# A change to a kernel

A Trainium2 kernel in raw Bass. Each change is traced through the code before it is run; then its result is given, and at the end why.

## The inputs

From the reference program:

~~~python
kernel_name = 'mk_decoder_postln_d1_seqx_r4_4ed880'
~~~

The reference program's inputs, by name, type and shape:

~~~text
x: float32 [4, 512, 512]
ctx_2048: float32 [4, 512, 512]
L0_attn_Wqkv: float32 [512, 1536]
L0_attn_bqkv: float32 [1536]
L0_attn_Wo: float32 [512, 512]
L0_attn_bo: float32 [512]
L0_xattn_w: float32 [512]
L0_xattn_u: float32 [512]
L0_ffn_gate_w: int32 [2048, 512]
L0_ffn_gate_scale: float32 [2048]
L0_ffn_up_w: int32 [2048, 512]
L0_ffn_up_scale: float32 [2048]
L0_ffn_down_w: int32 [512, 2048]
L0_ffn_down_scale: float32 [512]
~~~

## The kernel

This version passes the check below. Parts that the changes do not touch are left out, as marked.

~~~python
from contextlib import ExitStack
import concourse.bass as bass
from concourse import mybir
ALU = mybir.AluOpType
ACT = mybir.ActivationFunctionType
F32 = mybir.dt.float32
F16 = mybir.dt.float16
BF16 = mybir.dt.bfloat16
B, S, D, NH, HD, I = 4, 512, 512, 16, 32, 2048
P = 128
T = S // P
NG = B * T
NHG = 4 * NG
IT = I // P
WS = 64.0
SC = 1.0 / (float(HD) ** 0.5 * WS * WS)
EPS = 1e-5
# ... lines 18 to 24 left out
PARTS = ((0, 0, 128), (1, 512, 128), (2, 128, 128), (3, 640, 128), (4, 1024, 512), (5, 256, 128), (6, 768, 128),
         (5, 384, 128), (6, 896, 128))
PART_OF = {("q", 0): 0, ("k", 0): 1, ("q", 1): 2, ("k", 1): 3, ("v", 0): 4, ("q", 2): 5, ("k", 2): 6, ("q", 3): 7,
           ("k", 3): 8}
SBANK, TBANK, GBANK = (0, 1, 2), (3, 4), (5, 6, 7)
CONSTS = ("ident", "mask", "cnt", "clip", "some", "lt", "bv")
CONSTS2 = ("bo", "wc", "uc", "gs", "us")
WARM = 10
OHS = 6
SEVEN = (3,)
PAIRS = IT // 2
SIGNAL = {"snap1": "snap", "snap5": "snap", "snap6": "snap", "c11": "summed", "c12": "summed", "c22": "summed"}
PART_READ = {1: 1, 2: 0, 3: 0, 4: 3, 5: 1, 6: 2, 7: 2}
EARLY = 4
W_SPLIT = (7, 8, 9, 15)
V0_AT = (0, 9)
QK_AT = {2: (8, 17), 3: (10, 27), 4: (40, 51), 5: (57, 63), 6: (67, 75), 7: (80, 87), 8: (105, 113), 9: (124, 131),
         10: (136, 144), 11: (146, 151), 12: (166, 175), 13: (173, 195), 14: (194, 202), 15: (212, 228)}
V_AT = {1: (50, 59, 59, 82), 2: (117, 125, 133, 140), 3: (179, 193, 197, 204)}
WO_AT = {0: (87, 96, 100, 104), 1: (153, 155, 156, 167), 2: (203, 212, 216, 225)}
EARLY_AT = (245, 256)
FIN_AT = {0: (3, 0, 10), 1: (3, 1, 13), 2: (2, 0, 11), 3: (2, 0, 11), 4: (2, 1, 3), 5: (1, 0, 2), 6: (3, 1, 15),
          7: (4, 2, 10), 8: (3, 0, 14), 9: (4, 2, 5), 10: (1, 0, 7), 11: (4, 0, 7), 12: (3, 3, 6), 13: (3, 12, 15),
          14: (4, 2, 13)}
LAST_AT = (5, 5, 6)
WAIT = {'high': 1, 'low': 1, 'vtake': 1, 'r1': 2, 'norm': 4, 'exp': 4, 'eb': 0, 't1': 0, 't3': 0, 'oh': 2, 'ol': 2,
        'ek': 1, 'scan_q': 3, 'scan_p': 6, 'divide': 8, 'r2': 2, 'x2h': 1, 'x2l': 2, 'expand': 0}
WAIT_IN = {'r1': 6, 'norm': 1, 'ek': 0, 'scan_q': 1, 'scan_p': 1, 'divide': 2, 'r2': 0, 'x2h': 1, 'x2l': 2}
PIECE_AT = {'load_second': 43, 'small': 102, 'split_wo': 46, 'load_ds': 228}
WU_AT = (53, 74, 79, 119)
WU_ZERO = (85, 85, 135, 142)
WG_AT = (202, 212, 214, 215)
WG_ZERO = (226, 233, 241, 244)
REST_AT = (23, 46, 100, 80)
BO_AT = (34, 98, 129, 197)
XLOAD = {1: (3, 10, 21, 32), 2: (46, 69, 77, 87), 3: (133, 141, 154, 155)}
XSPLIT = {1: (17, 23, 37, 41), 2: (82, 85, 89, 97), 3: (152, 154, 158, 162)}
WKV_AT = {(0, 0): 111, (0, 1): 123, (0, 2): 133, (0, 3): 143, (1, 0): 191, (1, 1): 209, (1, 2): 262, (1, 3): 264,
          (2, 0): 267, (2, 1): 272, (2, 2): 275, (2, 3): 277, (3, 0): 289, (3, 1): 294, (3, 2): 296, (3, 3): 301}
YT_AT = {0: (156, 164, 174, 183), 1: (270, 270, 270, 270), 2: (284, 285, 286, 287), 3: (306, 306, 310, 310)}
X2_AT = {0: (225, 228, 230, 233), 1: (272, 272, 272, 272), 2: (290, 291, 294, 294), 3: (313, 313, 313, 313)}
WO_IN = (8, 8, 12, 13)
ZERO_IN = (5, 7, 7, 7, 8, 9, 10, 10, 12, 14, 14, 14, 14, 14, 14, 14)
WS_AT = {1: (284, 291), 2: (289, 301), 3: (307, 307), 4: (304, 306)}
WS_POOL = (0, 0, 0, 0)
HFB_POOL = (0, 0, 0, 0)
XLO_POOL = (0, 0, 0, 0)
KEYS = (0, 0, 0, 0)
TURN = ((4, 6, 5), (3, 4, 6), (3, 6, 5), (3, 4, 4))
OH_POOL = (0, 0, 0, 1, 1, 1, 0, 0, 0, 0, 1, 0, 0, 1, 0, 0)
XH_POOL = (0, 1, 1, 0)
COPIES = (5, 2, 0, 4, 1, 1, 0, 0, 0, 0, 0, 2, 0, 0, 0, 1)
class Timetable:
    def __init__(self):
        self.order, self.slot, self.held_back, self.place = [], 0, [], {}
        self.bank, self.before, self.unfinished = {}, {}, set()
# ... lines 81 to 86 left out
    def late(self, slots, task):
        self.held_back.append((self.slot + slots, task))
        self.held_back.sort(key=lambda x: x[0])
# ... lines 90 to 96 left out
    def unit(self, *piece, pool=None):
        pool = pool or self.pool
        def emptied(k):
            last = self.owner[k]
            never = (2 if last in self.unfinished else 1) << 30
            return (self.place.get(EMPTIED[last[0]](*last[1:]), never) if last else -1, self.turns[k])
# ... lines 103 to 113 left out
EMPTIED = {
# ... lines 115 to 117 left out
    "sv": lambda n: ("t1", n),
    "spread": lambda n, which: ("t3", n) if which else ("eb", n),
    "wo": lambda b, t: ("r1", b, t),
    "bvo": lambda: ("bo",),
    "x1t": lambda b, c: ("ek", b, c),
    "yt": lambda b, t: ("r2", b, t),
    "x2t": lambda b, c: ("xf" if b in SEVEN else "x2l", b, c),
# ... lines 125 to 134 left out
def timetable():
    tt = Timetable()
    add, late, tick = tt.add, tt.late, tt.tick
    def wait(what):
        return (WAIT_IN if tt.pool is ALL else WAIT)[what]
    def qk_units(n):
        def part(kind, p):
# ... lines 142 to 145 left out
            if p == 2:
                tt.unfinished.discard(("qk", n, kind))
                late(WAIT["high"], lambda: add("high", n, kind))
                late(WAIT["low"], lambda: low(kind))
        def low(kind):
# ... lines 151 to 154 left out
            if kind == "k" and n < 2:
                late(0, lambda: add("stack", n))
        return [lambda kind=kind, p=p: part(kind, p) for kind in "qk" for p in range(3)]
    def v_units(b):
        def part(t, p):
# ... lines 160 to 163 left out
            if p == 2:
                tt.unfinished.discard(("v", b, t))
                late(WAIT["vtake"], lambda: add("vtake", b, t))
        return [lambda t=t, p=p: part(t, p) for t in range(T) for p in range(3)]
    def wo_units(b):
        def part(t, p):
# ... lines 170 to 174 left out
            if p == 2:
                tt.unfinished.discard(("wo", b, t))
                late(wait("r1"), lambda: residual(t))
        def residual(t):
            add("r1", b, t)
            if t == T - 1:
                add("rstd", 0, b, 0, T)
                late(wait("norm"), lambda: add("norm", 0, b, 0, T))
# ... lines 183 to 188 left out
    def weigh(H, i):
        add("weigh", H, i)
        late(WAIT["exp"], lambda: add("exp", H, i))
    def turn(H, item):
# ... lines 193 to 195 left out
        late(0, lambda: add("et2" if on_dve(H, item) else "et", H, item))
    def spread(n, which):
        tt.unit("spread", n, which)
        add("spread", n, which)
        if which == 0:
            add("widen", n)
            late(WAIT["eb"], lambda: add("eb", n))
    def normed(n):
        def first():
            add("t1", n)
            add("t2", n)
        tt.unfinished.discard(("pv", n))
        late(WAIT["t1"], first)
        return lambda: (late(WAIT["t3"], lambda: add("t3", n)), late(WAIT["oh"], lambda: add("oh", n)),
                        late(WAIT["ol"], lambda: add("ol", n)))
    def wkv(b, c):
        def ek():
            if b or c:
                tt.flush(("divide", *divmod(T * b + c - 1, T), T - 1))
            add("ek", b, c)
        tt.flush(("norm", 0, b, 0, T))
        tt.unit("x1t", b, c)
        add("x1t", b, c)
        late(wait("ek"), ek)
        late(wait("scan_q"), lambda: add("scan_q", b, c))
        late(wait("scan_p"), lambda: add("scan_p", b, c))
        for k in range(T):
            late(wait("divide") + k, lambda k=k: add("divide", b, c, k))
    def yt(b, t):
        def residual():
            add("r2", b, t)
            if t == T - 1:
                add("rstd", 1, b, 0, T)
                late(wait("norm"), lambda: add("norm", 1, b, 0, T))
                if b < 2:
                    add("load_ct", 2 * b + 1)
        tt.flush(("divide", b, T - 1, T - 1))
        tt.unit("yt", b, t)
        add("yt", b, t)
        late(wait("r2"), residual)
    def x2t(b, c):
        tt.flush(("norm", 1, b, 0, T))
        tt.unit("x2t", b, c)
        add("x2t", b, c)
        if b in SEVEN:
            late(wait("x2h"), lambda: quarters(b, c))
            return
        late(wait("x2h"), lambda: add("x2h", b, c))
        late(wait("x2l"), lambda: add("x2l", b, c))
# ... lines 245 to 253 left out
    def gu_parts(b, it, pools):
        def part(p):
            name = "gate" if p < 2 else "up"
            if it == 0 and p == 0:
                tt.flush(("x2l", b, T - 1))
# ... lines 259 to 298 left out
            else:
                add("c22", b, m)
        for it in (2 * m, 2 * m + 1):
            add("silu", b, it)
        for it in (2 * m - 2, 2 * m - 1) if m else ():
            add("hh", b, it)
            add("hl", b, it)
        for it in (2 * m, 2 * m + 1):
            add("hfb", b, it)
    def fourth(b, m):
        if m < 0:
            return
        tt.unfinished.discard(("sa", b, m))
        add("p", b, m, 4)
        for it in (2 * m, 2 * m + 1):
            add("hfa", b, it)
    def seven_last(b):
        fourth(b, PAIRS - 1)
        for it in (IT - 2, IT - 1):
            add("hh", b, it)
            add("hl", b, it)
    def y(b, t):
        tt.unit("y", b, t)
        add("y", b, t)
        add("yd", b, t)
        add("r3", b, t)
        add("rstd", 2, b, t, t + 1)
        late(1, lambda: last(b, t))
    def y_quarters():
        for q in range(4):
            tt.unit("y_cut", q)
            add("y_cut", q)
            add("yd_cut", q)
            add("r3_cut", q)
        add("aggr_cut")
        add("rstd", 2, B - 1, T - 1, T)
        late(1, lambda: last(B - 1, T - 1))
    def last(b, t):
        add("norm", 2, b, t, t + 1)
        add("out", b, t)
    add("loads")
    add("split_x", 0, 0)
    add("split_w", 0)
    for k in (1, 2, 3):
        add("split_x", 0, k)
    add("split_w", 1)
    add("scale_bqk")
    first, second, vs0 = qk_units(0), qk_units(1), v_units(0)
    for u in first[:3]:
        u()
    add("split_w", 2)
    add("split_w", 3)
    tick()
    for u in first[3:]:
        u()
# ... lines 354 to 381 left out
    def split_wo():
# ... lines 383 to 385 left out
        late(1, lambda: (add("bo"), add("load_ct", 0)))
# ... lines 387 to 405 left out
    for k in range(T):
# ... lines 407 to 410 left out
        for b in range(B):
            at(YT_AT[b][k], lambda b=b, k=k: yt(b, k))
            at(X2_AT[b][k], lambda b=b, k=k: x2t(b, k))
        for b in range(1, B):
            piece(XLOAD[b][k], "load_x", b, k)
            piece(XSPLIT[b][k], "split_x", b, k)
    for b in range(B):
# ... lines 418 to 444 left out
    for n in range(NG):
# ... lines 446 to 460 left out
        late(WAIT["expand"], lambda n=n: add("expand", n))
# ... lines 462 to 468 left out
    def finish_last(it):
        if it == LAST_AT[0]:
            tt.unit("pv", NG - 1)
            add("pv", NG - 1)
        if it == LAST_AT[1]:
            spread(NG - 1, 0)
            tt.unit("sv", NG - 1)
            add("sv", NG - 1)
        if it == max(LAST_AT[:2]):
            rest[NG - 1] = normed(NG - 1)
            add("load_ct", 2)
        if it == LAST_AT[2]:
            spread(NG - 1, 1)
            rest[NG - 1]()
    wo3 = wo_units(B - 1)
# ... lines 484 to 488 left out
    for b in range(B):
# ... lines 490 to 502 left out
        for t in range(T):
            if (b, t) == (B - 1, T - 1):
# ... lines 505 to 516 left out
    def wait_ge(self, sem, value):
        if self.had.get(id(sem), 0) < value:
            self.had[id(sem)] = value
            self.e.wait_ge(sem, value)
def decoder_layer(nc, xT, x, ctxT, wqkv, bqk, bv, wo, bo, wcol, ucol, gateT, gsc, upT, usc, downT, dsc,
                  cmask, ccnt, clt, out):
    with ExitStack() as ctx:
        build(nc, ctx, xT, x, ctxT, wqkv, bqk, bv, wo, bo, wcol, ucol, gateT, gsc, upT, usc, downT, dsc,
              cmask, ccnt, clt, out)
def build(nc, ctx, xT, x, ctxT, wqkv, bqk, bv, wo, bo, wcol, ucol, gateT, gsc, upT, usc, downT, dsc,
          cmask, ccnt, clt, out):
    def sb(stack, name, shape, dt):
        return stack.enter_context(nc.sbuf_tensor(name, shape, dt))
    with ExitStack() as a:
        STG2 = sb(a, "stg2", [P, T, 512], F32)
    wu = sb(ctx, "wu", [P, T, I], F16)
    woh, wol = sb(ctx, "woh", [P, T, D], F16), sb(ctx, "wol", [P, T, D], F16)
    X = [sb(ctx, f"x{b}", [P, T, D], F32) for b in range(B)]
    CT = sb(ctx, "ct", [P, T, S], F32)
    EK, EKV = (sb(ctx, n, [P, S], F32) for n in ("ek", "ekv"))
    EK2S = [sb(ctx, f"ek2_{k}", [P, S], F32) for k in (0, 1)]
    G2, C2 = (sb(ctx, n, [P, IT], F32) for n in ("g2", "c2"))
    PS, QS_ = sb(ctx, "ps", [P, S + 1], F32), sb(ctx, "qs_", [P, S + 1], F32)
    MASK, IDENT = sb(ctx, "mask", [P, S], F32), sb(ctx, "ident", [P, P], F32)
    LT = sb(ctx, "lt", [P, P], F32)
    SUF = sb(ctx, "suf", [P, 2], F32)
    CNT, SOME = sb(ctx, "cnt", [P, 16], F32), sb(ctx, "some", [P, 16], F32)
    CLIP = sb(ctx, "clip", [P, T], F32)
    BO = sb(ctx, "bo", [P, D], F32)
    DS = BO
    BQK, BV = sb(ctx, "bqk", [P, 8], F32), sb(ctx, "bv", [P, T], F32)
# ... lines 548 to 558 stand in the diff
        QS, KS = sb(a, "qs", [P, 2, 4, S], F16), sb(a, "ks", [P, 2, 4, S], F16)
        XT = sb(a, "xt", [P, 2, S], F32)
        xh, xl = sb(a, "xh", [P, T, S], F16), sb(a, "xl", [P, T, S], F16)
        HILO = {"q": sb(a, "qhl", [P, 2, S], F16), "k": sb(a, "khl", [P, 2, S], F16)}
        VV = sb(a, "v", [P, 2, T, D], F32)
        EE = sb(a, "ee", [P, 7 * 1280], F32)
        WIDE, EB = (sb(a, n, [P, S], F32) for n in ("wide", "eb"))
        oh, ol = sb(a, "oh", [P, OHS, S], F16), sb(a, "ol", [P, OHS, S], F16)
    with ExitStack() as f:
        wg = sb(f, "wg", [P, T, I], F16)
        RING01 = sb(f, "ring01", [P, 4, S], F32)
        wd = sb(f, "wd", [P, IT, D], F16)
        x2h, x2l = sb(f, "x2h", [P, 2, T, S], F16), sb(f, "x2l", [P, 2, T, S], F16)
        HS = [(sb(f, f"hh{it}", [P, S], BF16), sb(f, f"hl{it}", [P, S], F16)) for it in range(IT)]
        S2A = sb(f, "s2a", [P, I], F16)
        SNAP1 = sb(f, "snap1", [P, S], F32)
        sb(f, "pad1", [P, 256], F32)
        CT2 = sb(f, "ct2", [P, T, S], F32)
        RING2 = sb(f, "ring2", [P, 2, S], F32)
        YS = sb(f, "ys", [P, 2, D], F32)
        S1A, S1B, S2B = (sb(f, n, [P, I], F16) for n in ("s1a", "s1b", "s2b"))
    CTS = [CT, CT, CT2, CT]
    RINGS = [(RING01[:, 0, :], RING01[:, 1, :]), (RING01[:, 2, :], RING01[:, 3, :]), (RING2[:, 0, :], RING2[:, 1, :])]
    X0H = X[0][:].bitcast(F16).rearrange("p t n -> p (t n)")
    WSUM = {1: (S1A[:], S1B[:]), 2: (S2A[:], S2B[:]), 3: tuple(w[:].rearrange("p k n -> p (k n)") for w in (woh, wol)),
            4: (X0H[:, 0:I], X0H[:, I:2 * I])}
    XE = {2: CT2[:].bitcast(F16).rearrange("p t n -> p (t n)"), 3: X[1][:].bitcast(F16).rearrange("p t n -> p (t n)")}
# ... lines 586 to 592 left out
    PSB = ctx.enter_context(nc.psum_tensor("psb", [P, 8, 512], F32))
    SCR = nc.dram_tensor("parts", (NG, 2, 2, P, S), F16).ap()
# ... lines 595 to 602 left out
    bank, before = tt.bank, tt.before
    sems = {}
    def sem(name):
        if name not in sems:
            sems[name] = ctx.enter_context(nc.semaphore("s_" + name))
        return sems[name]
    count, done = {}, {}
    for name, *a in tt.order:
# ... lines 611 to 615 left out
        done[(name, *a)] = count[key]
    def by(name, *a):
        return sem(SIGNAL.get(name, name)), done[(name, *a)]
# ... lines 619 to 628 left out
    def by_ws(j, kk):
        return sem(f"ws{j}"), done["ws", j, kk]
    def by_norm(kind, b, t):
        return sem(f"norm{kind}"), 4 * b + t + 1
# ... lines 633 to 640 left out
    def by_emptied(unit):
        last = before[unit]
        return by(*EMPTIED[last[0]](*last[1:])) if last else None
# ... lines 644 to 651 left out
    def token_part(b, k):
        s, extra = b % 2, XE[b]
        if k < 2:
            cut = slice(2, 4) if k == 0 else slice(0, 2)
            return RING01[:, cut, :], x2h[:, s, cut, :], x2l[:, s, cut, :]
# ... lines 657 to 660 left out
    def moving(b, j, kk, low):
        s, xt = b % 2, x2l if low else x2h
# ... lines 663 to 682 left out
        kind, g = [key for key, q in PART_OF.items() if q == p][0]
# ... lines 684 to 690 left out
    def weight_sum(e, q, j, kk):
        a, c, op = {1: (wu[:, kk, :], wu[:, 2 + kk, :], ALU.add), 2: (WSUM[1][kk], wg[:, kk, :], ALU.subtract),
                    3: (wg[:, kk, :], wu[:, kk, :], ALU.subtract),
                    4: (wg[:, 2 + kk, :], WSUM[2][kk], ALU.subtract)}[j]
        q.wait_ge(*by("wo", B - 1, T - 1))
        if j == 4:
            q.wait_ge(sem("out0"), 16 * T)
        if j in (2, 4):
            q.wait_ge(*by_ws(j // 2, kk))
        e.tensor_tensor(WSUM[j][kk], a, c, op).then_inc(sem(f"ws{j}"), 1)
    def x_part_low(e, q, b, k):
        src, high, dst = token_part(b, k)
        q.wait_ge(*by("xhi", b, k))
        e.tensor_tensor(dst, src, high, ALU.subtract).then_inc(sem("xlo"), 1)
    def hf_half(e, q, b, it, first):
        m, k = divmod(it, 2)
        cut = slice(0, HALF_S) if first else slice(HALF_S, S)
        at = pair(b, m)[:, k, cut]
        q.wait_ge(*by("silu", b, it))
        if first:
            q.wait_ge(*by_p(b, m, 4))
            up = PSB[:, bank["sa", b, m], k * HALF_S:(k + 1) * HALF_S]
        else:
            q.wait_ge(*by("c22", b, m))
            up = SNAP5[m % 2][:, k * HALF_S:(k + 1) * HALF_S]
        e.scalar_tensor_tensor(out=at, in0=at, scalar=C2[:, it:it + 1], in1=up, op0=ALU.mult,
                               op1=ALU.mult).then_inc(sem("hfa" if first else "hfb"), 1)
    block = ctx.enter_context(nc.Block())
    @block.tensor
    def _(e):
        pe = Waiting(e)
        def emptied(unit):
            if before[unit]:
                pe.wait_ge(*by_emptied(unit))
        def qk(n, kind, p):
            b, g = divmod(n, T)
            c0 = P * "qk".index(kind)
            bk = bank["qk", n, kind]
            if p == 0:
                emptied(("qk", n, kind))
                pe.wait_ge(sem("wh"), done["split_w", PART_OF[kind, g]])
            elif p == 1:
                pe.wait_ge(*by("split_w", PART_OF[kind, g]))
            wt, xt = ((WQK[g][0], xh), (WQK[g][1], xh), (WQK[g][0], xl))[p]
            for k in range(T):
                if p == 0:
                    pe.wait_ge(*by("split_x", b, k))
                elif p == 2:
                    pe.wait_ge(*by_split_x(b, k))
                mm = e.matmul(PSB[:, bk, :], wt[:, k, c0:c0 + P], xt[:, k, :], start=(p == 0 and k == 0),
                              stop=(p == 2 and k == T - 1))
            if p == 2:
                mm.then_inc(sem("qk"), 1)
        def v(b, t, p):
            bk = bank["v", b, t]
            if p == 0:
                emptied(("v", b, t))
                pe.wait_ge(sem("wh"), done["split_w", PART_OF["v", 0]])
# ... lines 749 to 819 left out
        def bias():
# ... lines 821 to 831 left out
        def gate_up(name, b, it, half):
            bk, wt, s = bank[name, b, it], wg if name == "gate" else wu, b % 2
            if half == 0:
                emptied((name, b, it))
                pe.wait_ge(*by("x2h", b, T - 1))
                pe.wait_ge(*by("x2l", b, T - 1))
                pe.wait_ge(*by_zero("wg", T - 1))
                pe.wait_ge(*by_zero("wu", T - 1))
            for k in (2 * half, 2 * half + 1):
                for xt in (x2h, x2l):
                    mm = e.matmul(PSB[:, bk, :], wt[:, k, it * P:(it + 1) * P], xt[:, s, k, :],
                                  start=(k == 0 and xt is x2h), stop=(k == T - 1 and xt is x2l))
            if half:
# ... lines 845 to 870 left out
        def y_cut(q):
            bk, cut, b, rows = bank["y_cut", q], slice(q * P, (q + 1) * P), B - 1, slice((T - 1) * P, T * P)
# ... lines 873 to 894 left out
        for name, *a in tt.order:
# ... lines 896 to 911 left out
            elif name == "bvo":
                bias()
            elif name == "x1t":
# ... lines 915 to 917 left out
                flip("x1t", b, c, lambda t: X[b][:, t, c * P:(c + 1) * P])
# ... lines 919 to 923 left out
            elif name == "x2t":
# ... lines 925 to 927 left out
                flip("x2t", b, c, lambda t: X[b][:, t, c * P:(c + 1) * P])
# ... lines 929 to 937 left out
    def _(e):
# ... lines 939 to 945 left out
        def split_w(p):
            c, a0, width = PARTS[p]
            act.wait_ge(sem(f"w{c}"), 16)
            e.activation(split_to(p, 0), split_from(p), ACT.Copy, scale=WS).then_inc(sem("wh"), 1)
        def high(n, kind):
# ... lines 951 to 955 left out
            e.activation(HILO[kind][:, 0, :], PSB[:, bank["qk", n, kind], :], ACT.Identity,
                         bias=col).then_inc(sem("high"), 1)
        def vtake(b, t):
# ... lines 959 to 962 left out
            e.activation(VV[:, b % 2, t, :], PSB[:, bank["v", b, t], :], ACT.Copy,
                         scale=1.0 / WS).then_inc(sem("vtake"), 1)
        def exp(H, i):
# ... lines 966 to 968 left out
            e.activation(dst, dst, ACT.Exp, bias=NM[:, n % 4, col:col + 1], scale=-1.0,
# ... lines 970 to 980 left out
        def emx(n):
            act.wait_ge(*by("weigh", 4 * n + 3, 0))
            act.wait_ge(sem("nt"), 1)
            e.activation(EM[:, n % 4, :], NM[:, n % 4, :], ACT.Exp, bias=NT[:, 0:1]).then_inc(sem("emx"), 1)
        def eb(n):
            act.wait_ge(sem("spread0"), n + 1)
            if n:
                act.wait_ge(*by("ol", n - 1))
            e.activation(EB[:], PSB[:, bank["spread", n, 0], :], ACT.Copy).then_inc(sem("eb"), 1)
        def o_high(n):
            act.wait_ge(*by("t3", n))
            if n >= OHS:
                act.wait_ge(*by("wo", (n - OHS) // T, T - 1))
            e.activation(oh[:, n % OHS, :], EB[:], ACT.Copy).then_inc(sem("oh"), 1)
        def ek(b, c):
            z = T * b + c
            act.wait_ge(*by("x1t", b, c))
            act.wait_ge(sem("small"), 6)
            if z:
                act.wait_ge(sem("scan_q"), z)
                act.wait_ge(sem("ekv"), z)
            src = PSB[:, bank["x1t", b, c], :]
            e.activation(EK[:], src, ACT.Exp, bias=NMU[:, c:c + 1]).then_inc(sem("ek1"), 1)
            if z >= 2:
                act.wait_ge(sem("y2"), z - 1)
            e.activation(EK2S[z % 2][:], src, ACT.Exp, bias=MU2[:, c:c + 1]).then_inc(sem("ek"), 1)
        def x2_high(b, c):
            act.wait_ge(*by("x2t", b, c))
            if b >= 2:
                act.wait_ge(*by("up", b - 2, IT - 1))
            if b == 0:
                act.wait_ge(*by("qk", NG - 1, "k"))
                act.wait_ge(*by("v", B - 1, T - 1))
            elif b == 1:
                act.wait_ge(*by_put(NG - 1, "q"))
                act.wait_ge(*by_put(NG - 1, "k"))
            e.activation(x2h[:, b % 2, c, :], PSB[:, bank["x2t", b, c], :], ACT.Copy, scale=WS).then_inc(sem("x2h"), 1)
        def x_full(b, c):
            act.wait_ge(*by("x2t", b, c))
            act.wait_ge(*by("hl", b - 1, IT - 1))
            e.activation(RING01[:, c, :], PSB[:, bank["x2t", b, c], :], ACT.Copy, scale=WS).then_inc(sem("xf"), 1)
        def x_part_high(b, k):
            src, dst, _ = token_part(b, k)
            act.wait_ge(*by("xf", b, T - 1))
            if k:
                act.wait_ge(*by("xt", b, k))
            if k < 2:
                act.wait_ge(*by_gate_up(b - 2))
            elif b == 2:
                act.wait_ge(*by("yt", b, T - 1))
            else:
                act.wait_ge(sem("out1"), 16 * T)
# ... lines 1033 to 1056 left out
        def silu(b, it):
# ... lines 1058 to 1060 left out
            e.activation(pair(b, m)[:, k, :], pair(b, m)[:, k, :], ACT.Silu, scale=G2[:, it:it + 1]).then_inc(sem("silu"), 1)
# ... lines 1062 to 1066 left out
        def th(b, it):
# ... lines 1068 to 1071 left out
            if early(b, it):
                e.activation(ring(b, it)[0], PSB[:, bank["gate", b, it], :], ACT.Tanh,
                             scale=GT[:, it:it + 1]).then_inc(sem("th"), 1)
            else:
                e.activation(ring(b, it)[0], PSB[:, bank["gate", b, it], :], ACT.Silu,
                             scale=G2[:, it:it + 1]).then_inc(sem("th"), 1)
        def hh(b, it):
# ... lines 1079 to 1081 left out
            elif it >= 4:
                act.wait_ge(*by("pv", NG - 1))
                act.wait_ge(*by("sv", NG - 1))
            e.activation(HS[it][0][:], ring(b, it)[1], ACT.Copy).then_inc(sem("hh"), 1)
        def zero(name, k):
            dst = WF[name][0]
            act.wait_ge(sem(f"{name}_in{k * T // dst.shape[1]}"), 16)
            act.wait_ge(sem("zp"), 1)
            e.activation(dst[:, k, :], dst[:, k, :], ACT.Identity, bias=ZP[:, 0:1]).then_inc(sem("zero_" + name), 1)
        for name, *a in tt.order:
            if name == "split_x" and not XH_POOL[a[0]]:
                split_x(*a)
            elif name == "split_w":
                split_w(*a)
            elif name == "high":
                high(*a)
            elif name == "stack" and a[0] == 0:
                act.wait_ge(*by_put(0, "k"))
                for r in range(4):
                    e.dma_start(*stacked(0, "k", r)).then_inc(sem("stackk0"), 16)
            elif name == "vtake":
                vtake(*a)
            elif name == "exp":
                exp(*a)
            elif name == "et":
                et(*a)
            elif name == "emx":
                emx(*a)
            elif name == "eb":
                eb(*a)
            elif name == "oh" and not OH_POOL[a[0]]:
                o_high(*a)
            elif name == "split_wo":
                act.wait_ge(sem("wo_in"), 16)
                e.activation(woh[:], CT[:], ACT.Copy, scale=WS).then_inc(sem("woh"), 1)
            elif name == "small":
                act.wait_ge(*by_consts2())
                e.activation(EW[:], WC[:], ACT.Exp).then_inc(sem("ew"), 1)
            elif name == "ek":
                ek(*a)
            elif name == "x2h":
                x2_high(*a)
            elif name == "th":
                th(*a)
            elif name == "xf":
                x_full(*a)
            elif name == "xhi":
                x_part_high(*a)
            elif name in ("snap1", "snap5", "snap6"):
                snap(*a, int(name[-1]))
            elif name == "silu":
                silu(*a)
            elif name == "hh" and a[0] in SEVEN:
                hh_seven(*a)
            elif name == "hh":
                hh(*a)
            elif name == "zero" and a[0] == "wd":
                zero(*a)
    @block.vector
    def _(e):
        dve = Waiting(e)
        def split_w(p):
            c, a0, width = PARTS[p]
            dve.wait_ge(sem("wh"), done["split_w", p])
            e.scalar_tensor_tensor(out=split_to(p, 1), in0=split_from(p), scalar=WS, in1=split_to(p, 0),
                                   op0=ALU.mult, op1=ALU.subtract).then_inc(sem("split_w"), 1)
# ... lines 1148 to 1175 left out
        def t1_t2(n):
# ... lines 1177 to 1181 left out
            e.tensor_tensor(EB[:, 3 * P - 1:S - 1], sums[:, 3 * P:S], EB[:, 3 * P - 1:S - 1], ALU.mult)
            dve.wait_ge(sem("suf"), 2 * n + 1)
            e.tensor_tensor(SUF[:, 0:1], sums[:, P:P + 1], SUF[:, 1:2], ALU.add).then_inc(sem("suf"), 1)
            for i, rest in ((2, sums[:, 3 * P:3 * P + 1]), (1, SUF[:, 1:2]), (0, SUF[:, 0:1])):
# ... lines 1186 to 1189 left out
                op = e.scalar_tensor_tensor(out=EB[:, cut], in0=sums[:, c0:(i + 1) * P], scalar=rest, in1=EB[:, cut],
                                            op0=ALU.add, op1=ALU.mult)
            op.then_inc(sem("t1"), 1)
            dve.wait_ge(*by("t1", n))
            dve.wait_ge(*by("pv", n))
            e.tensor_tensor(EB[:], PSB[:, bank["pv", n], :], EB[:], ALU.add).then_inc(sem("t2"), 1)
        def t3(n):
            dve.wait_ge(*by("t2", n))
            dve.wait_ge(sem("spread1"), n + 1)
            e.tensor_tensor(EB[:], EB[:], PSB[:, bank["spread", n, 1], :], ALU.mult).then_inc(sem("t3"), 1)
        def stats(kind, b, t, name):
            z = 4 * kind + b
            dve.wait_ge(*by(name, b, t))
            e.bn_stats(ST[:, kind, t, :], X[b][:, t, :]).then_inc(sem(f"bs{kind}"), 1)
            dve.wait_ge(sem(f"bs{kind}"), 4 * b + t + 1)
            e.bn_aggr(MV[:, z, t, :], ST[:, kind, t, :]).then_inc(sem(f"ba{kind}"), 1)
        def r1(b, t):
            dve.wait_ge(*by("wo", b, t))
            dve.wait_ge(sem("xb"), 4 * b + t + 1)
            e.scalar_tensor_tensor(out=X[b][:, t, :], in0=PSB[:, bank["wo", b, t], :], scalar=1.0 / WS,
                                   in1=X[b][:, t, :], op0=ALU.mult, op1=ALU.add).then_inc(sem("r1"), 1)
            stats(0, b, t, "r1")
        def r2(b, t):
            dve.wait_ge(*by("yt", b, t))
# ... lines 1214 to 1223 stand in the diff
            for t in range(t0, t1):
                e.tensor_scalar(X[b][:, t, :], X[b][:, t, :], MV[:, z, t, 0:1], RS[:, z, t:t + 1], ALU.subtract,
                                ALU.mult).then_inc(sem(f"norm{kind}"), 1)
        def scan_q(b, c):
            z = T * b + c
            dve.wait_ge(sem("ek1"), z + 1)
            if not KEYS[b]:
                dve.wait_ge(sem(f"ct{b}"), 16)
                e.tensor_tensor(EKV[:], EK[:], CTS[b][:, c, :], ALU.mult).then_inc(sem("ekv"), 1)
            dve.wait_ge(sem("ew"), 1)
            if z:
                dve.wait_ge(sem("den"), z)
            e.tensor_tensor_scan(QS_[:, 1:S + 1], EW[:, c:c + 1].broadcast_to([P, S]), EK[:], 0.0, ALU.mult,
                                 ALU.add).then_inc(sem("scan_q"), 1)
        def scan_p(b, c):
            z = T * b + c
            dve.wait_ge(sem("ekv"), z + 1)
            if z:
                dve.wait_ge(sem("num"), z)
            e.tensor_tensor_scan(PS[:, 1:S + 1], EW[:, c:c + 1].broadcast_to([P, S]), EKV[:], 0.0, ALU.mult,
                                 ALU.add).then_inc(sem("scan_p"), 1)
        def divide(b, c, k):
            cut = slice(k * P, (k + 1) * P)
            dve.wait_ge(sem("den"), T * b + c + 1)
            e.reciprocal(EK2S[c % 2][:, cut], EK2S[c % 2][:, cut]).then_inc(sem("rcp"), 1)
        def zero(name, k):
# ... lines 1250 to 1252 left out
        def x2_low(b, c):
            s = b % 2
            dve.wait_ge(*by("x2h", b, c))
            e.scalar_tensor_tensor(out=x2l[:, s, c, :], in0=PSB[:, bank["x2t", b, c], :], scalar=WS, in1=x2h[:, s, c, :],
                                   op0=ALU.mult, op1=ALU.subtract).then_inc(sem("x2l"), 1)
        def aa(b, it):
            dve.wait_ge(*by("th", b, it))
            th = ring(b, it)[0]
            e.scalar_tensor_tensor(out=th, in0=th, scalar=1.0,
                                   in1=PSB[:, bank["gate", b, it], :], op0=ALU.add,
                                   op1=ALU.mult).then_inc(sem("aa"), 1)
        def hf(b, it):
            gated, half = ring(b, it)
# ... lines 1266 to 1270 left out
            e.scalar_tensor_tensor(out=half, in0=gated, scalar=col,
                                   in1=PSB[:, bank["up", b, it], :], op0=ALU.mult, op1=ALU.mult).then_inc(sem("hf"), 1)
# ... lines 1273 to 1291 left out
            e.tensor_tensor(pair(b, m)[:, :, 0:HALF_S], PSB[:, bank["sb", b, m], :].rearrange("p (k n) -> p k n", k=2),
                            SNAP1[:].rearrange("p (k n) -> p k n", k=2), ALU.add).then_inc(sem("summed"), 1)
# ... lines 1294 to 1302 left out
        def yd(b, t):
            j = b * T + t
            dve.wait_ge(*by("y", b, t))
            dve.wait_ge(*by("ol", NG - 1))
            dve.wait_ge(*by("wo", B - 1, T - 1))
# ... lines 1308 to 1310 left out
            e.tensor_tensor(YS[:, j % 2, :], PSB[:, bank["y", b, t], :], DS[:], ALU.mult).then_inc(sem("yd"), 1)
        def r3(b, t):
# ... lines 1313 to 1315 left out
            e.tensor_tensor(X[b][:, t, :], YS[:, j % 2, :], X[b][:, t, :], ALU.add).then_inc(sem("r3"), 1)
            stats(2, b, t, "r3")
        e.memset(wol[:, 0, :], 0.0).then_inc(sem("zeros"), 1)
        def yd_cut(q):
            cut = slice(q * P, (q + 1) * P)
            dve.wait_ge(*by("y_cut", q))
            dve.wait_ge(sem("r3"), 4 * B - 2)
            e.tensor_tensor(YS[:, 1, cut], PSB[:, bank["y_cut", q], 0:P], DS[:, cut], ALU.mult).then_inc(sem("yd_cut"), 1)
        def r3_cut(q):
            cut = slice(q * P, (q + 1) * P)
            x = X[B - 1][:, T - 1, cut]
# ... lines 1327 to 1330 left out
        for name, *a in tt.order:
# ... lines 1332 to 1337 left out
            elif name == "aggr_cut":
                dve.wait_ge(sem("bs_cut"), 4)
                e.bn_aggr(MV[:, 2 * B + B - 1, T - 1, :], ST4[:]).then_inc(sem("ba2"), 1)
            elif name == "scale_bqk":
                dve.wait_ge(sem("bqk"), 16)
                e.tensor_scalar(BQK[:], BQK[:], WS, None, ALU.mult).then_inc(sem("scale_bqk"), 1)
# ... lines 1344 to 1351 left out
            elif name == "t1":
                t1_t2(*a)
            elif name == "t3":
                t3(*a)
            elif name == "bo":
                dve.wait_ge(*by("bvo"))
                dve.wait_ge(*by_consts2())
                e.tensor_tensor(BO[:], PSB[:, bank["bvo",], :], BO[:], ALU.add).then_inc(sem("bo"), 1)
            elif name == "split_wo":
                dve.wait_ge(sem("woh"), 1)
                dve.wait_ge(sem("warm"), 1)
                for k in range(T):
                    e.scalar_tensor_tensor(out=wol[:, k, :], in0=CT[:, k, :], scalar=WS, in1=woh[:, k, :], op0=ALU.mult,
                                           op1=ALU.subtract).then_inc(sem("wol"), 1)
            elif name == "small":
                dve.wait_ge(*by_consts2())
                e.tensor_scalar(NMU[:], UC[:], 0.0, -1.0, ALU.max, ALU.mult).then_inc(sem("small"), 1)
                e.tensor_scalar(MU2[:], UC[:], 0.0, None, ALU.min).then_inc(sem("small"), 1)
                e.tensor_scalar(GT[:], GS[:], 0.5 / WS, None, ALU.mult).then_inc(sem("small"), 1)
                e.tensor_scalar(G2[:], GS[:], 1.0 / WS, None, ALU.mult).then_inc(sem("small"), 1)
                e.tensor_scalar(C2[:], US[:], 1.0 / WS, None, ALU.mult).then_inc(sem("small"), 1)
                e.scalar_tensor_tensor(out=CC[:], in0=GS[:], scalar=0.5 / (WS * WS), in1=US[:], op0=ALU.mult,
                                       op1=ALU.mult).then_inc(sem("small"), 1)
            elif name == "r1":
# ... lines 1376 to 1383 stand in the diff
                scan_q(*a)
            elif name == "scan_p":
                scan_p(*a)
            elif name == "divide":
                divide(*a)
            elif name == "zero" and a[0] != "wd":
                zero(*a)
            elif name == "x2l":
                x2_low(*a)
            elif name == "aa":
                aa(*a)
            elif name == "hf":
                hf(*a)
            elif name == "ws" and not WS_POOL[a[0] - 1]:
                weight_sum(e, dve, *a)
            elif name == "xt":
                x_sum(*a)
            elif name == "xlo" and not XLO_POOL[a[0]]:
                x_part_low(e, dve, *a)
            elif name == "c11":
                c11(*a)
            elif name == "c12":
                c12(*a)
            elif name == "c22":
# ... lines 1408 to 1417 left out
    def _(e):
        pool = Waiting(e)
        def split_x(b, k):
            if XH_POOL[b]:
# ... lines 1422 to 1425 left out
                e.tensor_scalar(xh[:, k, :], staged(b, k), 1.0, 0.0, ALU.mult, ALU.add).then_inc(sem("split_x"), 1)
            pool.wait_ge(*by("split_x", b, k))
            e.tensor_tensor(xl[:, k, :], staged(b, k), xh[:, k, :], ALU.subtract).then_inc(sem(f"xl{k % 2}"), 1)
        def emx(n):
# ... lines 1430 to 1432 left out
            e.tensor_tensor(D2[:, r, :], EM[:, r, :], CNT[:], ALU.mult).then_inc(sem("d2a"), 1)
# ... lines 1434 to 1437 left out
            v = src[:, n % 4, :].rearrange("p (h i) -> p i h", h=4)
            return v.unsqueeze(3).broadcast_to([P, T, 4, 32])
        def expand(n):
            pool.wait_ge(*by("emx", n))
            pool.wait_ge(*by_consts())
            e.tensor_tensor(EM[:, n % 4, :], EM[:, n % 4, :], SOME[:], ALU.mult).then_inc(sem("some"), 1)
            pool.wait_ge(sem("some"), n + 1)
            if n:
                pool.wait_ge(sem("spread1"), n)
            e.tensor_scalar(WIDE[:].rearrange("p (i h r) -> p i h r", i=T, h=4), widened(EM, n), 1.0, 0.0, ALU.mult,
                            ALU.add).then_inc(sem("ex"), 1)
        def widen(n):
            pool.wait_ge(*by("expand", n))
            pool.wait_ge(sem("spread0"), n + 1)
            e.tensor_scalar(WIDE[:].rearrange("p (i h r) -> p i h r", i=T, h=4), widened(D2, n), 1.0, 0.0, ALU.mult,
                            ALU.add).then_inc(sem("rx"), 1)
        def o_high(n):
            pool.wait_ge(*by("t3", n))
            if n >= OHS:
                pool.wait_ge(*by("wo", (n - OHS) // T, T - 1))
            e.tensor_scalar(oh[:, n % OHS, :], EB[:], 1.0, 0.0, ALU.mult, ALU.add).then_inc(sem("oh"), 1)
        def o_low(n):
            pool.wait_ge(*by("oh", n))
# ... lines 1461 to 1469 stand in the diff
                pool.wait_ge(sem("ek1"), z + 1)
                pool.wait_ge(sem(f"ct{b}"), 16)
                if z:
                    pool.wait_ge(sem("scan_p"), z)
                e.tensor_tensor(EKV[:], EK[:], CTS[b][:, c, :], ALU.mult).then_inc(sem("ekv"), 1)
            pool.wait_ge(sem("one"), z + 1)
            pool.wait_ge(sem("ekv"), z + 1)
            e.tensor_tensor(CTS[b][:, c, :], EK2S[c % 2][:], CTS[b][:, c, :], ALU.mult).then_inc(sem("c2"), 1)
            pool.wait_ge(sem("c2"), z + 1)
            pool.wait_ge(sem("scan_q"), z + 1)
            pool.wait_ge(sem("edge"), 2)
            e.tensor_tensor(EK2S[c % 2][:], EK2S[c % 2][:], QS_[:, 0:S], ALU.add).then_inc(sem("den"), 1)
        def scan_p(b, c):
            z = T * b + c
            pool.wait_ge(sem("scan_p"), z + 1)
            e.tensor_tensor(CTS[b][:, c, :], CTS[b][:, c, :], PS[:, 0:S], ALU.add).then_inc(sem("num"), 1)
        def divide(b, c, k):
            z = T * b + c
            if k == T - 1:
                pool.wait_ge(sem("num"), z + 1)
                pool.wait_ge(sem("rcp"), 4 * z + 4)
                e.tensor_tensor(CTS[b][:, c, :], CTS[b][:, c, :], EK2S[c % 2][:], ALU.mult).then_inc(sem("y2"), 1)
        def load_f(name, k):
            dst, src = WF[name]
            m = dst.shape[1] // T
            if name == "wg":
                pool.wait_ge(*by_stack(NG - 3 + k // 2, "k"))
                if k < 2:
                    pool.wait_ge(*by("v", B - 1, T - 1))
                else:
                    pool.wait_ge(*by("qk", NG - 6 + k, "k"))
# ... lines 1501 to 1505 left out
                        src.rearrange("(k p) n -> p k n", p=P)[:, m * k:m * k + m, :]).then_inc(sem(f"{name}_in{k}"), 16)
        def hl(b, it):
            pool.wait_ge(*by("hh", b, it))
            e.tensor_tensor(HS[it][1][:], pair(b, it // 2)[:, it % 2, :] if b in SEVEN else ring(b, it)[1], HS[it][0][:], ALU.subtract).then_inc(sem("hl"), 1)
        e.memset(NT[:], -10000.0).then_inc(sem("nt"), 1)
        e.memset(ZP[:], -128.0).then_inc(sem("zp"), 1)
        for name, *a in tt.order:
            if name == "split_x":
                split_x(*a)
            elif name == "emx":
                emx(*a)
            elif name == "expand":
                expand(*a)
            elif name == "widen":
                widen(*a)
            elif name == "oh" and OH_POOL[a[0]]:
                o_high(*a)
            elif name == "ol":
                o_low(*a)
            elif name == "add_bo":
                b = a[0]
                pool.wait_ge(sem(f"x{b}"), 16)
                pool.wait_ge(*by("bo"))
# ... lines 1529 to 1535 stand in the diff
                rstd(*a)
            elif name == "ek":
                pool.wait_ge(*by("ek", *a))
                e.memset(EK2S[a[1] % 2][:, 0:1], 1.0).then_inc(sem("one"), 1)
            elif name == "scan_q":
                scan_q(*a)
            elif name == "scan_p":
                scan_p(*a)
            elif name == "divide":
                divide(*a)
            elif name == "load_f":
                load_f(*a)
            elif name == "hl":
                hl(*a)
            elif name == "ws" and WS_POOL[a[0] - 1]:
                weight_sum(e, pool, *a)
            elif name == "xlo" and XLO_POOL[a[0]]:
                x_part_low(e, pool, *a)
            elif name == "hfb" and HFB_POOL[a[0]]:
                hf_half(e, pool, *a, False)
    @block.sync
    def _(e):
        sp = Waiting(e)
# ... lines 1559 to 1575 left out
        for name, *a in tt.order:
# ... lines 1577 to 1598 left out
            elif name == "load_rest":
                b = a[0]
                e.dma_start(X[b][:], x.rearrange("(b t p) d -> b p t d", p=P, t=T)[b]).then_inc(sem(f"x{b}"), 16)
# ... lines 1602 to 1607 left out
            elif name == "load_ct":
                b = a[0]
                if b == 2:
                    sp.wait_ge(*by("pv", NG - 1))
# ... lines 1612 to 1617 left out
            elif name == "load_ds":
                sp.wait_ge(sem("xb"), 4 * B)
                e.dma_start(DS[:], dsc).then_inc(sem("ds"), 16)
            elif name == "out":
                b, t = a
                sp.wait_ge(*by_norm(2, b, t))
                e.dma_start(outT[b, t], X[b][:, t, :]).then_inc(sem(f"out{min(b, 2)}"), 16)
# ... lines 1625 to 1642 left out
def kernel(x, ctx_2048, L0_attn_Wqkv, L0_attn_bqkv, L0_attn_Wo, L0_attn_bo, L0_xattn_w, L0_xattn_u,
# ... lines 1644 to 1651 left out
    x = np.asarray(x).reshape(B * S, D)
    bqkv = np.asarray(L0_attn_bqkv)
    cmask, ccnt, clt = constants()
    ins = {
        "xT": c(x.T), "x": c(x), "ctxT": c(np.asarray(ctx_2048).reshape(B * S, D).T),
# ... lines 1657 to 1670 left out
    args.append(nc.dram_tensor("out_0", (B * S, D), F32, kind="ExternalOutput").ap())
    decoder_layer(nc, *args)
    r = run(nc, [arrays], core_ids=[0])
    return r.results[0]["out_0"].reshape(B, S, D)
~~~

## The check

Each version is built for the chip and then run in the instruction-level simulator with its race detector on. The run must end, and the outputs must be finite and agree with the reference within bounds. A version can fail by a data race, a semaphore race, a deadlock, NaN or inf, wrong values, a read of memory that it has not written, or a refusal by the build. The simulator fills memory that was never written with NaN and refuses most reads of bytes that still belong to an earlier tile.

## Change 1, to the kernel above

~~~diff
--- before.py
+++ after.py
@@ -548,11 +548,11 @@
     WC, UC = sb(ctx, "wc", [P, T], F32), sb(ctx, "uc", [P, T], F32)
     EW, NMU, MU2 = sb(ctx, "ew", [P, T], F32), sb(ctx, "nmu", [P, T], F32), sb(ctx, "mu2", [P, T], F32)
     GS, US, GT, CC = (sb(ctx, n, [P, IT], F32) for n in ("gs", "us", "gt", "cc"))
-    NT, ZP, HALF = sb(ctx, "nt", [P, 1], F32), sb(ctx, "zp", [P, 1], F32), sb(ctx, "half", [P, T], F32)
+    NT, ZP = sb(ctx, "nt", [P, 1], F32), sb(ctx, "zp", [P, 1], F32)
     NM, DEN, EM, D2 = (sb(ctx, n, [P, 4, 16], F32) for n in ("nm", "den", "em", "d2"))
     ST, MV = sb(ctx, "st", [P, 3, T, 6], F32), sb(ctx, "mv", [P, 12, T, 2], F32)
     ST4 = sb(ctx, "st4", [P, 4, 6], F32)
-    VE, RS = sb(ctx, "ve", [P, 12, T], F32), sb(ctx, "rs", [P, 12, T], F32)
+    RS = sb(ctx, "rs", [P, 12, T], F32)
     with ExitStack() as a:
         WV = [sb(a, f"wv{k}", [P, T, D], F16) for k in (0, 1)]
         WQK = [[sb(a, f"wqk{g}{k}", [P, T, 2 * P], F16) for k in (0, 1)] for g in range(T)]
@@ -1214,10 +1214,6 @@
             dve.wait_ge(*by_norm(0, b, t))
             e.tensor_tensor(X[b][:, t, :], PSB[:, bank["yt", b, t], :], X[b][:, t, :], ALU.add).then_inc(sem("r2"), 1)
             stats(1, b, t, "r2")
-        def rstd(kind, b, t0, t1):
-            z = 4 * kind + b
-            dve.wait_ge(sem(f"ba{kind}"), 4 * b + t1)
-            e.tensor_scalar(VE[:, z, t0:t1], MV[:, z, t0:t1, 1], EPS, None, ALU.add).then_inc(sem("ve"), 1)
         def norm(kind, b, t0, t1):
             z = 4 * kind + b
             dve.wait_ge(*by("rstd", kind, b, t0, t1))
@@ -1376,8 +1372,6 @@
                 r1(*a)
             elif name == "r2":
                 r2(*a)
-            elif name == "rstd":
-                rstd(*a)
             elif name == "norm":
                 norm(*a)
             elif name == "scan_q":
@@ -1461,9 +1455,8 @@
             e.tensor_tensor(ol[:, n % OHS, :], EB[:], oh[:, n % OHS, :], ALU.subtract).then_inc(sem("ol"), 1)
         def rstd(kind, b, t0, t1):
             z = 4 * kind + b
-            pool.wait_ge(sem("ve"), done["rstd", kind, b, t0, t1])
-            pool.wait_ge(sem("half"), 1)
-            e.tensor_tensor(RS[:, z, t0:t1], VE[:, z, t0:t1], HALF[:, t0:t1], ALU.pow).then_inc(sem("rstd"), 1)
+            pool.wait_ge(sem(f"ba{kind}"), 4 * b + t1)
+            e.tensor_scalar(RS[:, z, t0:t1], MV[:, z, t0:t1, 1], EPS, -0.5, ALU.add, ALU.pow).then_inc(sem("rstd"), 1)
         def scan_q(b, c):
             z = T * b + c
             if KEYS[b]:
@@ -1529,7 +1522,6 @@
                 for t in range(T):
                     e.tensor_tensor(X[b][:, t, :], X[b][:, t, :], BO[:], ALU.add).then_inc(sem("xb"), 1)
             elif name == "small":
-                e.memset(HALF[:], -0.5).then_inc(sem("half"), 1)
                 e.memset(PS[:, 0:1], 0.0).then_inc(sem("edge"), 1)
                 e.memset(QS_[:, 0:1], 0.0).then_inc(sem("edge"), 1)
             elif name == "rstd":
~~~

### Trace

1. The hunks in order.
   - Hunk 1a drops `HALF`, a [P, T] float32 buffer of 16 bytes per partition.
   - Hunk 1b drops `VE`, [P, 12, T] float32, 192 bytes per partition. `RS` stays.
   - Hunk 2 removes the vector-queue function `rstd`: its wait on `ba{kind}`, its write of `VE` and its increment of `ve`.
   - Hunk 3 removes the vector dispatch of the task "rstd".
   - Hunk 4 changes the gpsimd-queue `rstd`. The waits on `ve` and `half` become a wait on `ba{kind}`, and the `tensor_tensor` pow becomes a `tensor_scalar` that adds EPS and raises to -0.5, reading `MV` directly.
   - Hunk 5 removes the memset of `HALF` and the increment of `half`.

2. Hunks 1a and 1b: does any printed line still name the removed buffers or semaphores? `HALF` appeared in its allocation, the memset and the pow. `VE` appeared in its allocation, the vector add and the pow. All are gone. `HALF_S` in `hf_half` is another name. `sem("ve")` and `sem("half")` had their printed increments and waits removed together, so no printed wait is left without its producer. Lines left out could hold another use, but nothing printed points to one.

3. Does the space shift break an overlay? The stacks `a` and `f` both come after the `ctx` tensors, and the removed tensors lie before both. Any shift applies equally to the two, so which tensor in `a` overlaps which tensor in `f` does not change. The removed sizes, 16 and 192 bytes, are multiples of 4, so float32 and float16 starts stay element aligned. Space only shrinks.

4. Hunk 4, the operands. `RS[:, z, t0:t1]` is [P, t1-t0] and `MV[:, z, t0:t1, 1]` is [P, t1-t0] with a step of 2 elements, that is 8 bytes. Both are SBUF and float32, and GpSimd touches no PSUM here. Kinds 0 and 1 give 4 columns. Kind 2 gives 1 column, from calls such as `add("rstd", 2, b, t, t + 1)`. Shapes agree in every case.

5. Is a two-op `tensor_scalar` with pow legal on this queue? The same queue already runs two-op `tensor_scalar` with immediates, as in `widened(EM, n), 1.0, 0.0, ALU.mult, ALU.add`. It also already ran `ALU.pow` in the removed `tensor_tensor`. The new line joins those two forms with immediates EPS and -0.5. The Trainium skill does not say that pow is barred, nor does it list pow for this instruction on GpSimd. This leaves a residual doubt, not a finding.

6. Arithmetic. The old path was (var + EPS) stored as float32, then raised to -0.5 taken from a tile. The new path is op0 add EPS, then op1 pow -0.5, with the operands in the order (in op0 s1) op1 s2. So the base is var + EPS and the exponent is -0.5. The values agree up to rounding at most. A variance is not negative, so the base is at least 1e-5 and no NaN arises.

7. Who writes `MV` before the new read? `stats` does `e.bn_aggr(MV[:, z, t, :], ST[:, kind, t, :]).then_inc(sem(f"ba{kind}"), 1)`, with z = 4·kind + b.
   - First trip: kind 0, b 0, t0 0, t1 4. The gpsimd wait is `ba0` >= 4. The four aggregates for t = 0..3 make it 4.
   - Middle trip: kind 1, b 2, t 0..4 waits for `ba1` >= 12. Batches 0, 1 and 2 give 4 each.
   - A kind-2 trip: b 1, t 2 waits for `ba2` >= 4 + 3 = 7, the seventh aggregate in batch order.

   All increments come from one engine, whose queue the Trainium skill calls strict FIFO, so a count names a definite set of aggregates provided the task order follows (b, t). The removed vector wait used the very same threshold, `4 * b + t1`.

8. Last trip: kind 2, b 3, t 3. Here `r3_cut` and `aggr_cut` replace `stats`. `aggr_cut` writes `MV[:, 2 * B + B - 1, T - 1, :]`, index 11, and increments `ba2`. The new read is z = 8 + 3 = 11, column 3, after `ba2` >= 12 + 4 = 16. Fifteen ordinary aggregates plus this one give 16, and `y_quarters` adds "aggr_cut" before "rstd". The final read is covered.

9. Is the wait on `ba` across engines a completion signal? The increment is attached to the `bn_aggr` itself, so it fires when that instruction completes and its SBUF write is visible. The gpsimd queue then reads safely, with no intermediate step on the vector queue needed.

10. What did the removed vector wait on `ba` protect besides `VE`? `norm` reads `MV[:, z, t, 0:1]` as a pointer scalar on the vector engine, and the page on VectorE warns that a same-engine read after write needs a semaphore. `norm` keeps `dve.wait_ge(*by("rstd", kind, b, t0, t1))`. That increment comes from the gpsimd pow, which itself waits for `ba` at 4·b + t1. So the chain bn_aggr, `ba`, pow, `rstd`, norm orders the mean's read.

11. Does `norm` overwrite `X` before the statistics have read it? `stats` waits for `bs{kind}` at 4·b + t + 1 before each aggregate, so `bn_stats` has finished its read. The same chain then reaches `norm`.

12. Is `ST` overwritten while `bn_aggr` still reads it? The next writer of `ST[:, kind, t, :]` is batch b + 1. Between them on the vector queue stands `norm` of batch b, whose wait implies `ba`. The delay `WAIT['norm']` is 4 slots (1 once `tt.pool` is `ALL`), while `WO_AT` has batches 0 and 1 at 87..104 and 153..167.

13. Is the `rstd` count still right? The gpsimd loop increments `rstd` once per task, as before; no increment was added or dropped on that semaphore. `by("rstd", ...)` therefore names the same value. The old wait on `ve` used `done["rstd", ...]` with one vector increment per task, and it went together with its producer.

14. Deadlock: the gpsimd queue now waits for an event strictly earlier than `ve` was. The vector queue loses one instruction and one wait per task. No new edge runs backwards, so no cycle can be formed.

15. Hunk 5: the remaining memsets under "small" still give `edge` two increments, and `scan_q` still waits for `edge` >= 2. The gpsimd neighbours of the new `rstd` share neither `RS` nor `MV` with it. `RS` columns are distinct per z and t, so each is written once and read later by `norm`.

16. Weighing: no ordering fault, count mismatch or lost initialisation was found. The riskiest new access is the gpsimd read of `MV`, closed by `pool.wait_ge(sem(f"ba{kind}"), 4 * b + t1)`. The mean's read by `norm` is closed through `rstd`. The remaining risk is a refusal of the add-and-pow form on this engine, or an unseen use of a removed name. The forecast is a pass.

Verdict before the run: it passes the check (chance of passing: 88 in 100).

### Result

The version was refused by the build.

~~~text
AssertionError: tensor_scalar on nc.gpsimd: op0=add and op1=pow must each be one of bypass, add, subtract, mult, max, min, is_equal, is_gt, is_ge, is_le, is_lt, the Pool engine's TENSOR_SCALAR op set (neuron-cc: NCC_IXCG966 "Instruction engine check failed (Pool)"; a bit-vector op pair is a Vector-engine-only form there, NCC_IBIR766). not_equal and the bit-vector ops run on nc.vector.tensor_scalar; divide, pow, mod and abs_max on neither engine's tensor_scalar
  line 524, in decoder_layer: build(nc, ctx, xT, x, ctxT, wqkv, bqk, bv, wo, bo, wcol, ucol, gateT, gsc, upT, usc, downT, dsc,
  line 1411, in build: @block.gpsimd
  line 1528, in _: rstd(*a)
  line 1459, in rstd: e.tensor_scalar(RS[:, z, t0:t1], MV[:, z, t0:t1, 1], EPS, -0.5, ALU.add, ALU.pow).then_inc(sem("rstd"), 1)
~~~

## Trying a fix

The build refuses the `tensor_scalar` in the gpsimd `rstd`: with op0=add and op1=pow, the pow is outside the listed set. Hunk 4 set this off by joining the EPS add and the -0.5 power. Step 5 left the form as a doubt and inferred it from two others, a mult/add `tensor_scalar` and a `tensor_tensor` pow, but the set belongs to `tensor_scalar`. The message bars pow on the Vector engine's `tensor_scalar` too, so changing engine is no cure. A repair has to keep both stages on gpsimd: a mult/add `tensor_scalar` from `MV` into `RS`, a semaphore wait, then the earlier `tensor_tensor` pow in place. That needs `HALF` and its memset back, while `VE` and the vector step stay removed. Every other printed Pool `tensor_scalar` uses mult and add.

~~~diff
--- before.py
+++ after.py
@@ -549,5 +549,5 @@
     EW, NMU, MU2 = sb(ctx, "ew", [P, T], F32), sb(ctx, "nmu", [P, T], F32), sb(ctx, "mu2", [P, T], F32)
     GS, US, GT, CC = (sb(ctx, n, [P, IT], F32) for n in ("gs", "us", "gt", "cc"))
-    NT, ZP = sb(ctx, "nt", [P, 1], F32), sb(ctx, "zp", [P, 1], F32)
+    NT, ZP, HALF = sb(ctx, "nt", [P, 1], F32), sb(ctx, "zp", [P, 1], F32), sb(ctx, "half", [P, T], F32)
     NM, DEN, EM, D2 = (sb(ctx, n, [P, 4, 16], F32) for n in ("nm", "den", "em", "d2"))
     ST, MV = sb(ctx, "st", [P, 3, T, 6], F32), sb(ctx, "mv", [P, 12, T, 2], F32)
@@ -1457,5 +1457,8 @@
             z = 4 * kind + b
             pool.wait_ge(sem(f"ba{kind}"), 4 * b + t1)
-            e.tensor_scalar(RS[:, z, t0:t1], MV[:, z, t0:t1, 1], EPS, -0.5, ALU.add, ALU.pow).then_inc(sem("rstd"), 1)
+            e.tensor_scalar(RS[:, z, t0:t1], MV[:, z, t0:t1, 1], 1.0, EPS, ALU.mult, ALU.add).then_inc(sem("ve"), 1)
+            pool.wait_ge(sem("ve"), done["rstd", kind, b, t0, t1])
+            pool.wait_ge(sem("half"), 1)
+            e.tensor_tensor(RS[:, z, t0:t1], RS[:, z, t0:t1], HALF[:, t0:t1], ALU.pow).then_inc(sem("rstd"), 1)
         def scan_q(b, c):
             z = T * b + c
@@ -1523,4 +1526,5 @@
                     e.tensor_tensor(X[b][:, t, :], X[b][:, t, :], BO[:], ALU.add).then_inc(sem("xb"), 1)
             elif name == "small":
+                e.memset(HALF[:], -0.5).then_inc(sem("half"), 1)
                 e.memset(PS[:, 0:1], 0.0).then_inc(sem("edge"), 1)
                 e.memset(QS_[:, 0:1], 0.0).then_inc(sem("edge"), 1)
~~~

Mult and add are both in the allowed set, and the `tensor_tensor` pow was built before. The `ve` count rises once per task, now on gpsimd, so `done["rstd", ...]` still names the right value, and `norm` waits for the pow alone. `HALF` brings back 16 bytes that fitted before. The remaining risk is the direct `ba` wait across engines, or an order that the removed vector wait gave to `ST`; `norm` likely supplies that order in time. A pass is expected. Chance of passing: 90 in 100.

The patched version passed the check.

The pass confirms that the build accepts the two-instruction form and that the `ba{kind}` wait orders the read of `MV`; it was not run on a chip. The patch cures the fault for the check. It gives up removing `HALF`, `half` and `ve`, while `VE` and the vector step stay gone. "A repair has to keep both stages on gpsimd" is too strong: the original kernel's vector add passes, though it undoes that aim. No other printed line needs mending.

## Why change 1 failed

The rule comes from the message: an op's legality is judged per instruction and per engine, when the gpsimd block is traced at build time. Before the change, these lines were protected by keeping the power apart, as a `tensor_tensor` against the tile `HALF`, with only the EPS add in a `tensor_scalar`. Order and values played no part in the refusal.

On a chip. The build refuses this version, so no program exists and nothing reaches a chip.

The trace in hindsight. Step 5 went wrong. It took facts about two different instructions as support for a third form that no printed line uses, and left the matter as "a residual doubt, not a finding", although it decided the case.

The printed code held a hint rather than proof. The only pow was a `tensor_tensor` against a whole tile filled with one constant, at the cost of a memset, two semaphores (`half` and `ve`) and a separate vector add. Every other printed `tensor_scalar` uses add, mult, max, min or subtract.

The counts on `ba{kind}` in steps 7 and 8 (4, 12, 7, 16) and index 11 hold on recount, and the patched version passed with that same wait. Step 3 overlooked the earlier stack, also named `a`, that holds `STG2` and comes before the `ctx` tensors. The removed tensors are allocated after it, so its place does not move and the slip is harmless. Step 16 named the right remaining risk but forecast a pass, and it was wrong to call the gpsimd read of `MV` the riskiest new access: that read is ordered, and the op pair decided the case.

To carry over. When a change puts an ALU op into another instruction or on another engine, check the op against that instruction's own op set for that engine; pow accepted in a `tensor_tensor` says nothing about pow in a `tensor_scalar`.
